# A change to a kernel

A Trainium2 kernel in raw Bass. Each change is traced through the code before it is run; then its result is given, and at the end why.

## The inputs

From the reference program:

~~~python
kernel_name = 'mk_gnn_resnorm_d4_gnn_r8_439c59'
~~~

The reference program's inputs, by name, type and shape:

~~~text
x: float32 [12500, 32]
src: int32 [400000]
dst: int32 [400000]
edge_attr_3: float32 [400000, 3]
edge_weight: float32 [400000]
node_vec1: float32 [12500, 1]
L0_gnn_w: float32 [4, 32, 32]
L0_gnn_fc_w: float32 [1, 64]
L0_gnn_fc_b: float32 [1]
L0_gnn_bias: float32 [32]
L1_gnn_W: float32 [32, 32]
L1_gnn_b: float32 [32]
L2_gnn_w1: float32 [1, 64]
L2_gnn_b1: float32 [64]
L2_gnn_w2: float32 [64, 384]
L2_gnn_b2: float32 [384]
L3_gnn_W1: float32 [32, 64]
L3_gnn_b1: float32 [64]
L3_gnn_W2: float32 [64, 32]
L3_gnn_b2: float32 [32]
~~~

## The kernel

This version passes the check below. Parts that the changes do not touch are left out, as marked.

~~~python
import concourse.bass as bass
import concourse.mybir as mybir
import numpy as np
from contextlib import ExitStack
from math import factorial, pi, sqrt
F32 = mybir.dt.float32
BF16 = mybir.dt.bfloat16
I32 = mybir.dt.int32
U8 = mybir.dt.uint8
ALU = mybir.AluOpType
ACT = mybir.ActivationFunctionType
AX = mybir.AxisListType
P = 128
# ... lines 14 to 22 left out
TE = E // P
HEADS = 4
# ... lines 25 to 29 left out
SLOTS = 4
GPS = 4
TPS = GPS * TILES_PER_GROUP
MAX_GROUPS = (E + W * (GROUP - 1)) // GROUP
ITERS = -(-MAX_GROUPS // (SLOTS * GPS))
STEPS = ITERS * SLOTS
NG = STEPS * GPS
NT = NG * TILES_PER_GROUP
# ... lines 38 to 48 left out
MC = 1 << LOGC
# ... lines 50 to 52 left out
XGPS = 2
# ... lines 54 to 88 left out
CM = HEADS * (F + 1) + 1
# ... lines 90 to 140 left out
def resnorm_gnn_kernel(nc, a, out):
    ctx = ExitStack()
    with ctx:
        def sb(name, shape, dt=F32):
            return ctx.enter_context(nc.sbuf_tensor(name, shape, dt))
        def sem(name):
            return ctx.enter_context(nc.semaphore(name))
        def dram(name, shape):
            return nc.dram_tensor(name, shape, F32, kind="Internal").ap()
# ... lines 150 to 163 left out
        arena = sb("arena", [P, W * CM + W * C0])
        acc = arena[:, 0:W * CM]
        tabx = arena[:, W * CM:W * CM + W * C0].rearrange("p (w c) -> p w c", c=C0)
        srcs = sb("srcs", [P, TE], I32)
        dsts = sb("dsts", [P, TE], I32)
        key_att = sb("key_att", [P, NT], BF16)
# ... lines 170 to 173 left out
        hot = sb("hot", [P, 2, TPS, P])
# ... lines 175 to 201 left out
        iota = sb("iota", [P, P])
        iotaw = iota[:, 0:W]
        ident = sb("ident", [P, P])
        identb = sb("identb", [P, P], BF16)
        ones = sb("ones", [P, P])
        before = sb("before", [P, P])
# ... lines 208 to 242 left out
        hotb = [hot[:, b, :, :].rearrange("p t n -> p (t n)").bitcast(BF16)[:, 0:TPS * P]
                .rearrange("p (t n) -> p t n", n=P) for b in range(2)]
        hotT = sb("hotT", [P, 2, TPS, P], BF16)
# ... lines 246 to 251 left out
        carry = hotT[0:HEADS, :, :, :].rearrange("p b t n -> p (b t n)").bitcast(F32)[:, 0:9 * QROWS]             .rearrange("p (c q) -> p c q", c=9)
        carried = sb("carried", [P, 2, HEADS])
        starts = hot[:, :, :, :].rearrange("p b t n -> p (b t n)").bitcast(BF16)[:, 0:M]
        red = sb("red", [P, 2, TPS, CR])
        am = sb("am", [P, TPS, HEADS])
        zz = sb("zz", [P, 2, TPS, HEADS])
        logit = sb("logit", [P, TPS, HEADS])
        msg = sb("msg", [P, TPS, CM])
# ... lines 260 to 265 left out
        prod = srcs[:, 0:4 * 640].bitcast(F32).rearrange("p (t r k) -> p t r k", t=TPS // 2, k=16)
# ... lines 267 to 271 left out
        w1row = sb("w1row", [9 * TPS, HID + 1])
        w1parts = sb("w1parts", [9 * TPS, 3, HID + 1], BF16)
        row_of = sb("row_of", [9 * TPS, 3, TPS])
        w1sel = sb("w1sel", [9 * TPS, TPS, HID + 1], BF16)
        w1tmp = hotT[0:9 * TPS, :, :, :].rearrange("p b t n -> p (b t n)").bitcast(F32)[:, 0:TPS * (HID + 1)] \
            .rearrange("p (t h) -> p t h", t=TPS)
        b1col = sb("b1col", [HID + 1, 1])
        w2raw = sb("w2raw", [HID + 1, 384])
# ... lines 280 to 287 stand in the diff
        fcw = sb("fcw", [P, 2 * F])
        vrow = sb("vrow", [P, 2, HEADS, F])
        gm = sb("gm", [P, 1, HEADS])
        fcb = sb("fcb", [P, 1])
        bias0 = sb("bias0", [P, F])
        w1T = sb("w1T", [F, F])
        bias1 = sb("bias1", [P, F])
        g3w1 = sb("g3w1", [F, H2])
# ... lines 296 to 305 left out
        def chunk_rows(s, c):
            size = XGPS * CHUNK_EDGES * 3 * c
            return srcs[:, s * size // 2:(s + 1) * size // 2].bitcast(BF16).rearrange("p (g c) -> p g c", g=XGPS)
        hotT_row = [hotT[:, b, :, :].rearrange("p t n -> p (t n)") for b in range(2)]
        yb = hot[:, :, :, :].rearrange("p b t n -> p (b t n)")[:, 0:2 * PW * P].rearrange("p (b w n) -> p b w n", b=2, w=PW)
        yT = srcs[:, 0:2 * PW * P].bitcast(F32).rearrange("p (b w n) -> p b w n", b=2, w=PW)
        hb = msg[:, :, :].rearrange("p t c -> p (t c)")[:, 0:2 * PW * H2].rearrange("p (b w c) -> p b w c", b=2, w=PW)
        hT = dsts[0:H2, 0:2 * PW * P].bitcast(F32).rearrange("p (b w n) -> p b w n", b=2, w=PW)
# ... lines 314 to 319 stand in the diff
        loaded = sem("loaded")
        consts = sem("consts")
        digits_hot = sem("digits_hot")
        digits_used = sem("digits_used")
        digits_kept = sem("digits_kept")
        digits_turned = sem("digits_turned")
        pairs_hot = sem("pairs_hot")
# ... lines 327 to 370 left out
        tab_sent = sem("tab_sent")
        pay_in = [sem(f"pay_in{s}") for s in range(SLOTS)]
        nbr_in = [sem(f"nbr_in{s}") for s in range(SLOTS)]
        rec_in = [sem(f"rec_in{s}") for s in range(SLOTS)]
        rec_out = [sem(f"rec_out{s}") for s in range(SLOTS)]
        gat_in = {p_: [sem(f"gat_in{p_}_{s}") for s in range(SLOTS)] for p_ in (0, 3)}
        att_in = [sem(f"att_in{s}") for s in range(SLOTS)]
# ... lines 378 to 383 stand in the diff
        am_ready = sem("am_ready")
        logit_ready = sem("logit_ready")
        prob_ready = sem("prob_ready")
        msg_ready = sem("msg_ready")
        dT_raw = sem("dT_raw")
        dT_ready = sem("dT_ready")
        hid_raw = sem("hid_raw")
# ... lines 391 to 424 left out
        def nbr_count(k, i):
            return (i + (k * ITERS + 1)) * 16
        def gat_count(pas, i):
            return i * (16 * TPS) + 16 * TPS
        PE_ENGINE, DVE_ENGINE, ACT_ENGINE = mybir.EngineType.PE, mybir.EngineType.DVE, mybir.EngineType.Activation
        def group_windows(eng, which, win_tab, n):
            _, (word,) = nc.values_load_multi_w_load_instructions(
                win_tab[0:1, bass.ds(n, 1)], engines=(which,), min_val=0, max_val=(1 << (WIN_BITS * GPS)) - 1,
# ... lines 433 to 447 left out
        def _(sp):
            def load(dst, src):
                sp.dma_start(dst, src).then_inc(loaded, 16)
            sp.dma_start(srcs[:, :], a["src"].rearrange("(p t) -> p t", p=P)).then_inc(keys_in, 16)
            sp.dma_start(dsts[:, :], a["dst"].rearrange("(p t) -> p t", p=P)).then_inc(keys_in, 16)
# ... lines 453 to 473 left out
            def send_table(k, dst, c):
                sp.wait_ge(tab_ready, k + 1)
                view = tabx[:, :, :].rearrange("p w c -> p (w c)")[:, 0:W * c].rearrange("p (w c) -> p w c", c=c)
                sp.dma_start(node_rows(dst), view).then_inc(tab_sent, 16)
            def chunk_number_loads(pas, numbers):
                size = SLOTS * XGPS
                with sp.Fori(0, KEY_ITERS) as i:
                    for r in range(RING):
                        first = i * (RING * size) + r * size
                        sp.to_reg(first)
                        sp.wait_ge(step_done, i * KEYS + (BASE[pas] + (r + 2 - RING) * SLOTS))
                        sp.dma_start(nbx[:, r, :], numbers[:, bass.ds(first, size)]).then_inc(nbx_in[r], 16)
            def spread_moves(k, c, keys, rows):
                rows_v = rows.rearrange("(n p g) c -> p n g c", p=P, g=XGPS)
                keys_v = keys.rearrange("(m b) c -> m (b c)", b=SLOTS)
                def key_load(m, r):
                    sp.dma_start(row_keys_in[r], keys_v[bass.ds(m, 1), :].to_broadcast([P, SLOTS * XGPS * XGROUP])).then_inc(row_key_landed[r], 16)
                def step(i, s, final):
                    n = i * KEYS + s
                    if not final and s % SLOTS == SLOTS - 1:
# ... lines 494 to 496 left out
                    sp.dma_start(rows_v[:, bass.ds(n, 1), :, :],
# ... lines 498 to 501 left out
                with sp.Fori(0, KEY_ITERS - 1) as i:
# ... lines 503 to 506 left out
            def record_round(i, first, final):
                for s in range(SLOTS):
# ... lines 509 to 512 left out
                    if not final:
                        sp.dma_start(nbr[:, s, :], ids_dst[:, bass.ds(i * (SLOTS * TPS) + s * TPS, TPS)]).then_inc(nbr_in[s], 16)
# ... lines 515 to 520 left out
            def edge_round(i, late_store, late_load, first=False, late_step=None):
                for s in range(SLOTS):
# ... lines 523 to 531 left out
                    if first:
                        sp.wait_ge(step_done, BASE[PASS_L2] + s + 1)
                    else:
                        sp.wait_ge(hot_ready, i * SLOTS + (BASE[PASS_L2] + s + 1 - SLOTS))
# ... lines 536 to 550 left out
            def neighbour_load(i, s):
                sp.dma_start(nbr[:, s, :], nbr_src[:, bass.ds(i * (SLOTS * TPS) + s * TPS, TPS)]).then_inc(nbr_in[s], 16)
# ... lines 553 to 594 left out
            for s in range(SLOTS):
                sp.wait_ge(staged_out[s], 16 * ITERS)
# ... lines 597 to 599 left out
        def _(pool):
# ... lines 601 to 616 left out
            g.tensor_copy(identb[:, :], ident[:, :]).then_inc(consts, 1)
# ... lines 618 to 691 left out
            def chunk_gather(k, pas, c, rows):
                for s in range(SLOTS):
                    pool.wait_ge(spread_out[s], 16 * XITERS * (k + 1))
                with pool.Fori(0, KEY_ITERS) as i:
                    for r in range(RING):
                        pool.wait_ge(nbx_in[r], i * 16 + (16 * k * KEY_ITERS + 16))
                        for s in range(SLOTS):
                            pool.wait_ge(sums_ready, i * KEYS + (SUMS_BASE[pas] + r * SLOTS + s + 1 - SLOTS))
# ... lines 700 to 708 left out
            def geometry(n, s, stage, first=False):
# ... lines 710 to 717 left out
                else:
                    pool.wait_ge(geo_ops, n * GEO_OPS + 2)
                    pool.nop(nofuse=True)
                    g.tensor_tensor(g_v[:, b, :, :, 8:16], tA, tB, ALU.subtract).then_inc(geo_ops, 1)
            def radial_gather():
                def step(i, s, gathers, geo, with_late=False, first_late=False):
                    n = i * SLOTS + s
                    s1, s2 = (s + 1) % SLOTS, (s + 2) % SLOTS
                    if gathers:
                        gather_step(PASS_L2, i + (s + 2) // SLOTS, s2, False, range(0, TPS // 2))
# ... lines 728 to 730 left out
                    if gathers:
                        gather_step(PASS_L2, i + (s + 2) // SLOTS, s2, False, range(TPS // 2, TPS))
# ... lines 733 to 740 left out
                with pool.Fori(1, LATE_ROUNDS) as i:
                    for s in range(SLOTS):
                        step(i, s, True, True, True)
                with pool.Fori(LATE_ROUNDS, ITERS - 1) as i:
                    for s in range(SLOTS):
                        step(i, s, True, True)
                for s in range(SLOTS):
                    step(ITERS - 1, s, s < SLOTS - 2, s < SLOTS - 1)
# ... lines 749 to 757 left out
        def _(act):
            s_ = nc.scalar
            roots = [0]
            def root(dst, src):
                roots[0] += 1
                act.wait_ge(sq_in, roots[0])
                s_.activation(dst, src, ACT.Sqrt).then_inc(sq_out, 1)
            act.sem_inc(step_done, SLOTS)
# ... lines 766 to 770 left out
            with nc.allow_non_contiguous_dma(reason="one key per row"):
# ... lines 772 to 784 left out
            def hold(part, log, first, ahead=1):
                set_count[0] += ahead
                act.wait_ge(operand_set, set_count[0])
                s_.copy(sort_held(part, log, first), first).then_inc(operand_held, 1)
# ... lines 789 to 825 left out
            for s in range(SLOTS):
                act.wait_ge(adst_out[s], 16 * ITERS)
# ... lines 828 to 831 left out
            for s in range(SLOTS):
                act.wait_ge(staged_out[s], 16 * ITERS)
            act.wait_ge(seg_stored, 16)
            def attention_loads(i, s):
                tiles = bass.ds(i * (SLOTS * TPS) + s * TPS, TPS)
                act.wait_ge(step_done, i * SLOTS + (BASE[PASS_ATT] + s + 1))
                act.dma_start(gat[:, s, :, :], staged_v[:, tiles, :]).then_inc(att_in[s], 16)
                act.dma_start(emax[:, s, :, :].rearrange("p t h -> p (t h)"),
# ... lines 840 to 861 stand in the diff
                attention_step(ITERS - 1, s, True)
            def spread_rows(k, c, keys, rows):
                c3 = 3 * c
                rows_v = rows.rearrange("(n p g) c -> p n g c", p=P, g=XGPS)
                keys_v = keys.rearrange("(m b) c -> m (b c)", b=SLOTS)
                def key_load(m, r):
                    act.dma_start(row_keys_in[r], keys_v[bass.ds(m, 1), :].to_broadcast([P, SLOTS * XGPS * XGROUP])).then_inc(row_key_landed[r], 16)
                def step(i, s, first, final):
# ... lines 870 to 874 left out
                    if k:
                        s_.copy(chunk_rows(slot, c), banks[:, 2 * (s % 2):2 * (s % 2) + 2, 0:CHUNK_EDGES * c3]).then_inc(spread_read, 1)
                        return
                    s_.copy(chunk_rows(slot, c)[:, 0, :], bank[2 * (s % 2)][:, 0:CHUNK_EDGES * c3]).then_inc(spread_read, 1)
                    act.wait_ge(spread_read, n + (k * XSTEPS + 3))
                    act.wait_ge(spread_half, n + 1)
                    act.dma_start(rows_v[:, bass.ds(n, 1), :, :],
                                  chunk_rows(slot, c).rearrange("p (a g) c -> p a g c", a=1)).then_inc(spread_out[slot], 16)
                    if not final and s % SLOTS == SLOTS - 1:
# ... lines 884 to 890 left out
                with act.Fori(1, KEY_ITERS - 1) as i:
# ... lines 892 to 895 left out
            def project(k, m, second):
                with act.Fori(0, BATCHES // 2) as j:
                    for b in range(2):
                        act.wait_ge(yT_raw, j * 2 + (k * BATCHES + b + 1))
                        s_.copy(yT[0:m, b, :, :].rearrange("p w n -> p (w n)"), turned[b][0:m, :]).then_inc(yT_ready, 1)
                    if second:
                        for b in range(2):
                            act.wait_ge(hT_raw, j * 2 + (b + 1))
                            s_.copy(hT[:, b, :, :].rearrange("p w n -> p (w n)"), turned[b][0:H2, :]).then_inc(hT_ready, 1)
# ... lines 905 to 911 left out
            def weight_parts(i, s):
                act.wait_ge(pay_in[s], pay_count(PASS_L2, i))
                three = payv(s, PASS_L2).rearrange("p t c -> p (t c)").bitcast(BF16).rearrange("p (t c) -> p t c", c=2 * REC)[:, :, 4:7]
                s_.copy(wparts[:, s % 2, :, :].rearrange("p (k a) t -> p k a t", a=3),
                        three.rearrange("p t (k a) -> p k a t", a=1).to_broadcast([P, 3, 3, TPS])).then_inc(parts_made, 1)
            def keep_sums(n, q, win):
                act.wait_ge(acc_summed, n * GPS + (q + 1))
                s_.copy(acc[:, bass.ds(win * C2, C2)], bank[0][:, q * C2:(q + 1) * C2]).then_inc(acc_kept, 1)
            def step_kept(n):
                act.wait_ge(acc_kept, n * GPS + (GPS + 1))
                act.sem_inc(step_done, 1)
            def radial_round(i, s, first, final):
                n = i * SLOTS + s
                b = s % 2
                wins = None if first else group_windows(act, ACT_ENGINE, win_dst, n - 2)
                act.wait_ge(dT_raw, n + 1)
                s_.copy(dT[:, :], bank[7][0:9 * TPS, 0:P // 2].bitcast(BF16)).then_inc(dT_ready, 1)
                if not final:
# ... lines 930 to 935 left out
                s_.copy(rx[:, b, :, 0:3], payv(s, PASS_L2)[:, :, 4:7])
                s_.copy(rx[:, b, :, 3:5], payv(s, PASS_L2)[:, :, 4:6])
                s_.copy(fT[:, b, :, 0:3, :], fv1)
                s_.copy(fT[:, b, :, 3:5, :], fv1[:, :, 0:2, :]).then_inc(geo_ready, 1)
                s_.copy(g_v[:, b, :, :, 0:8], fv1)
                s_.copy(g_s[:, b, :, 0:8], fv[:, :, 0:8]).then_inc(geo_ready, 1)
                if not first:
                    for q in range(GPS - 1):
                        keep_sums(n - 2, q, wins[q])
                act.wait_ge(hid_raw, n + 1)
                for c in range(2):
                    last = s_.activation(hid[:, b, 4 * c:4 * c + 4, :].rearrange("p t n -> p (t n)"),
                                         bank[5 + c][0:HID + 1, :], ACT.Relu, bias=b1col[:, :])
                last.then_inc(hid_ready, 1)
                if not first:
                    keep_sums(n - 2, 3, wins[3])
                for t in range(TPS):
                    last = s_.activation(hot[:, b, t, :], iota[:, :], ACT.Abs, bias=payv(s, PASS_L2)[:, t, 0:1], scale=-1.0)
# ... lines 954 to 957 left out
                s_.activation(hot[:, b, :, :], hot[:, b, :, :], ACT.Relu, bias=ones[:, 0:1], scale=-1.0).then_inc(hot_ready, 1)
            def last_sums(n):
                wins = group_windows(act, ACT_ENGINE, win_dst, n)
                for q in range(GPS):
                    keep_sums(n, q, wins[q])
# ... lines 963 to 967 left out
            with act.Fori(1, ITERS - 1) as i:
                for s in range(SLOTS):
                    radial_round(i, s, False, False)
            for s in range(SLOTS):
                radial_round(ITERS - 1, s, False, s == SLOTS - 1)
# ... lines 973 to 981 left out
        def _(pe):
            t_ = nc.tensor
            pe.wait_ge(consts, 1)
            def pair_counts():
                def step(n, b, tiles, first=False, last=False):
                    pe.wait_ge(pairs_hot, n + 1)
                    for t in range(tiles):
                        mm = t_.matmul(bank[0][0:W, 0:W], pair_hot[b][0][:, t, :], pair_hot[b][1][:, t, :],
# ... lines 990 to 994 left out
                with pe.Fori(0, (full - 1) // 2) as i:
# ... lines 996 to 999 left out
                t_.transpose(bank[1][0:W, 0:W], pairs[0], ident[0:W, 0:W]).then_inc(pairs_turned, 1)
            def source_counts():
                def step(n, b, first=False, last=False):
                    pe.wait_ge(digits_hot, n + 1)
                    for g_ in range(DSTEP):
                        mm = t_.matmul(bank[0][0:HIGH * DIGITS, 0:DIGITS * DIGITS],
# ... lines 1006 to 1010 left out
                with pe.Fori(0, (DSTEPS - 1) // 2 - 1) as i:
# ... lines 1012 to 1016 left out
                t_.matmul(bank[1][0:HIGH * DIGITS, 0:DIGITS], high_same[0:HIGH * DIGITS, :], digit_sum[0:HIGH * DIGITS, :],
                          start=True, stop=True).then_inc(digits_turned, 1)
            def window_tables(turn, lo, hi):
                pe.wait_ge(grouped, turn)
                t_.matmul(bank[2][0:W, 0:hi - lo], before[0:W, 0:W], wcount[0:W, lo:hi], start=True, stop=True).then_inc(ended, 1)
                pe.wait_ge(compared, turn)
                b = 0
                for k in range(lo, hi):
                    parts = gge[k].shape[1] // (P * 3)
                    q = gge[k].shape[1] // parts
                    for part in range(parts):
                        last = t_.matmul(bank[b][0:1, 0:q], ones[0:W, 0:1], gge[k][0:W, part * q:(part + 1) * q],
# ... lines 1029 to 1032 left out
            def sort_turns(k, first, second, log, rows, spacing):
                n = k * (TURNS + 2)
                half_blocks = (1 << log) // (2 * P)
                def turn(n, of):
                    for half in range(2):
                        pe.wait_ge(sorted_in, n + half + 1)
                        for b in range(half * half_blocks, (half + 1) * half_blocks):
                            last = t_.transpose(flat[:, b * P:(b + 1) * P], of[:, b * P:(b + 1) * P], ident[:, :])
# ... lines 1041 to 1053 left out
                for half in range(2):
                    pe.wait_ge(sorted_in, n + half + 1)
                    for b in range(half * half_blocks, (half + 1) * half_blocks):
                        lo = b // spacing * (spacing * P) + b % spacing
                        last = t_.transpose(flat[:, b * P:b * P + rows], cur[0:rows, lo:lo + (P - 1) * spacing + 1:spacing],
                                            ident[0:rows, 0:rows])
# ... lines 1060 to 1069 left out
            def segment_turns():
                size = QROWS * TILES_PER_GROUP * HEADS
                pe.wait_ge(seg_loaded, 16)
                for n, k in enumerate(reversed(range(BLOCKS))):
                    if n >= 4:
                        pe.wait_ge(seg_taken, n - 3)
                    for c in range(TILES_PER_GROUP * HEADS):
                        lo = n % 4 * 1024 + c * P
                        at = k * size + c
                        last = t_.transpose(flat[0:QROWS, lo:lo + P], arena[:, at:at + (QROWS - 1) * 8 + 1:8], ident[:, :])
                    last.then_inc(seg_turned, 1)
                pe.wait_ge(ends_made, 1)
                for c in range(4):
                    last = t_.transpose(bank[0][0:HEADS, c * P:c * P + QROWS], ends4[0:QROWS, c, :], ident[0:QROWS, 0:QROWS])
                last.then_inc(ends_turned, 1)
                pe.wait_ge(ends_made, 2)
                for c in range(2):
                    last = t_.transpose(bank[1][0:QROWS, c * HEADS:(c + 1) * HEADS], carry[:, 7 + c, :], ident[0:HEADS, 0:HEADS])
                last.then_inc(ends_turned, 1)
                pe.wait_ge(seg_taken, BLOCKS + 1)
                for k in range(BLOCKS):
                    if k >= 4:
                        pe.wait_ge(seg_taken, BLOCKS + 1 + k - 3)
                    for j in range(TILES_PER_GROUP):
                        for h in range(HEADS):
                            lo = k % 4 * 1024 + j * 512 + h * QROWS
                            at = k * (HEADS * GROUP) + h * GROUP + j
                            last = t_.transpose(flat[:, lo:lo + QROWS], arena[0:QROWS, at:at + (P - 1) * 2 + 1:2],
                                                ident[0:QROWS, 0:QROWS])
                    last.then_inc(seg_turned, 1)
            segment_turns()
            def group_sums(hots, rows, where, groups):
                tiles = TPS // groups
                for q in range(groups):
                    for h in range(tiles):
                        t = q * tiles + h
                        last = t_.matmul(where(q), hots[:, t, :], rows(t), start=(h == 0), stop=(h == tiles - 1))
                last.then_inc(sums_ready, 1)
# ... lines 1108 to 1114 stand in the diff
                pe.wait_ge(hotT_ready, n + 1)
                flat = nodesp[:, :, :, :].rearrange("p w k c -> p (w k c)")
                for t in range(TPS):
                    last = t_.matmul(bank[6][:, 12 * t:12 * t + 12], hotT[:, s % 2, t, :],
# ... lines 1119 to 1126 stand in the diff
                if more:
                    att_transposes(n + 1, (s + 1) % SLOTS)
                if not first:
                    att_sums(n - 1, (s - 1) % SLOTS)
                if more:
                    att_nodes(n + 1, (s + 1) % SLOTS)
            att_transposes(0, 0)
            att_nodes(0, 0)
            for s in range(SLOTS):
                att_step(0, s, s == 0, True)
            with pe.Fori(1, ITERS - 1) as i:
                for s in range(SLOTS):
                    att_step(i, s, False, True)
            for s in range(SLOTS):
                att_step(ITERS - 1, s, False, s < SLOTS - 1)
            att_sums(STEPS - 1, SLOTS - 1)
            def project(k, m, w_, mo, second):
                with pe.Fori(0, BATCHES // 2) as j:
                    for b in range(2):
                        pe.wait_ge(y_ready, j * 2 + (k * BATCHES + b + 1))
                        pe.nop(nofuse=True)
                        for w in range(PW):
                            last = t_.transpose(turned[b][0:m, w * P:(w + 1) * P], yb[:, b, w, 0:m], ident[:, :])
                        last.then_inc(yT_raw, 1)
                    for b in range(2):
                        pe.wait_ge(yT_ready, j * 2 + (k * BATCHES + b + 1))
                        for w in range(PW):
                            last = t_.matmul(bank[4 + b][:, w * mo:(w + 1) * mo], yT[0:m, b, w, :], w_, start=True, stop=True)
                        last.then_inc(z_ready, 1)
                    if second is not None:
                        for b in range(2):
                            pe.wait_ge(h_ready, j * 2 + (b + 1))
                            pe.nop(nofuse=True)
                            for w in range(PW):
                                last = t_.transpose(turned[b][0:H2, w * P:(w + 1) * P], hb[:, b, w, :], ident[:, :])
                            last.then_inc(hT_raw, 1)
                        for b in range(2):
                            pe.wait_ge(hT_ready, j * 2 + (b + 1))
                            for w in range(PW):
                                last = t_.matmul(bank[6 + b][:, w * F:(w + 1) * F], hT[:, b, w, :], second, start=True, stop=True)
                            last.then_inc(z_ready, 1)
            def spread_rows(k, c, win_tab):
                c3 = 3 * c
                tabs = acc[:, 0:W * c3 // 2].bitcast(BF16)
                with pe.Fori(0, XITERS) as i:
                    for s in range(SLOTS):
# ... lines 1173 to 1175 left out
                        wins = pair[s % 2 * XGPS:(s % 2 + 1) * XGPS]
                        pe.wait_ge(spread_hot, n + (k * XSTEPS + SLOTS + 1))
                        pe.wait_ge(spread_read, n + (k * XSTEPS + 1))
                        for q in range(XGPS):
                            for j in range(CHUNK_EDGES):
                                last = t_.matmul(bank[2 * (s % 2) + q][:, j * c3:(j + 1) * c3],
                                                 hotT_row[s % 2][:, q * XGROUP + j:(q + 1) * XGROUP:CHUNK_EDGES],
                                                 tabs[:, bass.ds(wins[q] * c3, c3)], start=True, stop=True)
                        last.then_inc(spread_raw, 1)
            def collect_rows(k, c, base):
                c3 = 3 * c
                with pe.Fori(0, XITERS) as i:
                    for s in range(SLOTS):
                        pe.wait_ge(hot_ready, i * SLOTS + (base + s + 1))
                        pe.wait_ge(chunks_in[s], i * 32 + (32 * k * XITERS + 32))
                        rows = chunk_rows(s, c)
                        group_sums(hotb[s % 2],
# ... lines 1193 to 1198 left out
            def weight_rows(n, s):
                pe.wait_ge(parts_made, n + 1)
                pe.nop(nofuse=True)
                t_.transpose(bank[7][0:9 * TPS, 0:P // 2].bitcast(BF16),
                             wparts[:, s % 2, :, :].rearrange("p k t -> p (k t)"), identb[:, :]).then_inc(dT_raw, 1)
            def hidden(n, half):
                pe.wait_ge(dT_ready, n + 1)
                for t in range(4 * half, 4 * half + 4):
                    last = t_.matmul(bank[5 + t // 4][0:HID + 1, (t % 4) * P:(t % 4 + 1) * P],
# ... lines 1208 to 1210 left out
            def radial_sums(n, s, q, win):
                where = bank[0][:, q * C2:(q + 1) * C2]
                if q == 0:
                    pe.wait_ge(hot_ready, n + (BASE[PASS_L2] + 1))
# ... lines 1215 to 1217 left out
                t_.matmul(where, ident[:, :], acc[:, bass.ds(win * C2, C2)], start=True, stop=False)
                for t in range(TILES_PER_GROUP * q, TILES_PER_GROUP * (q + 1)):
                    last = t_.matmul(where, hot[:, s % 2, t, :], red[:, s % 2, t, 8:CR], start=False,
                                     stop=t == TILES_PER_GROUP * (q + 1) - 1)
                last.then_inc(acc_summed, 1)
            def radial_step(i, s, first, more):
                n = i * SLOTS + s
                wins = None if first else group_windows(pe, PE_ENGINE, win_dst, n - 1)
                for p in range(TPS // 2):
# ... lines 1227 to 1229 left out
                    for h in range(2):
                        last = t_.matmul(bank[1 + 2 * (p % 2) + h][:, 0:384], hid_rows[:, s % 2, 2 * p + h, :], w2rows[:, :],
                                         start=True, stop=True)
                    last.then_inc(r_ready, 1)
                    if more and p == 0:
                        weight_rows(n + 1, (s + 1) % SLOTS)
                    if more and p == 2:
                        hidden(n + 1, 0)
                    if not first and p > 0:
                        radial_sums(n - 1, (s - 1) % SLOTS, p - 1, wins[p - 1])
                    if more and p == 3:
                        hidden(n + 1, 1)
                    if not first and p == 3:
                        radial_sums(n - 1, (s - 1) % SLOTS, 3, wins[3])
# ... lines 1244 to 1249 left out
            with pe.Fori(1, ITERS - 1) as i:
                for s in range(SLOTS):
                    radial_step(i, s, False, True)
            for s in range(SLOTS):
                radial_step(ITERS - 1, s, False, s < SLOTS - 1)
            wins = group_windows(pe, PE_ENGINE, win_dst, STEPS - 1)
            for q in range(GPS):
                radial_sums(STEPS - 1, SLOTS - 1, q, wins[q])
# ... lines 1258 to 1263 left out
        def _(dve):
# ... lines 1265 to 1287 left out
            v.memset(msg[:, :, CM - 1:CM], 1.0).then_inc(fill_set, 1)
# ... lines 1289 to 1312 left out
            def source_counts():
# ... lines 1314 to 1324 left out
                def step(n, b):
# ... lines 1326 to 1332 left out
                    v.tensor_tensor(
# ... lines 1334 to 1336 left out
                        ALU.is_equal).then_inc(digits_hot, 1)
# ... lines 1338 to 1481 left out
            def chunk_keys(k, cur):
                n_ = M // CHUNK_EDGES
                first = cur.bitcast(I32)[:, 0:M:CHUNK_EDGES]
                key, tmp = chunkA[:, 0:n_].bitcast(I32), chunkA[:, n_:MC].bitcast(I32)
# ... lines 1486 to 1641 left out
            def source_list():
# ... lines 1643 to 1662 left out
                v.tensor_copy(gm[:, 0, 0:1], iota[:, 0:1]).then_inc(listed, 1)
# ... lines 1664 to 1673 left out
            def id_list():
                key = sortA[:, 0:TE].bitcast(I32)
# ... lines 1676 to 1689 left out
            def edge_list(k, ends, others, key_tab, numbers):
# ... lines 1691 to 1701 left out
                v.tensor_copy(gm[:, 0, 0:1], iota[:, 0:1]).then_inc(row_keys_made, 1)
# ... lines 1703 to 1722 left out
            for h in range(HEADS):
# ... lines 1724 to 1730 left out
                v.tensor_copy(gm[:, 0, 0:1], iota[:, 0:1]).then_inc(whr_used, 1)
# ... lines 1732 to 1743 left out
            for k in range(PARTS):
# ... lines 1745 to 1760 left out
                v.tensor_tensor(ch_part[:, :, 2], ch_rest, ch_part[:, :, 1], ALU.subtract)
# ... lines 1762 to 1770 left out
                v.tensor_copy(gm[:, 0, 0:1], iota[:, 0:1]).then_inc(chunk_made, 1)
# ... lines 1772 to 1792 left out
            edge_list(0, srcs, dsts, key_src, from_src)
            edge_list(1, dsts, srcs, key_dst, from_dst)
            dve.wait_ge(row_keys_sent, 32)
            dve.sem_inc(row_keys_made, 1)
            def segment_max():
# ... lines 1798 to 1834 left out
                v.tensor_copy(gm[:, 0, 0:1], iota[:, 0:1]).then_inc(ends_made, 1)
# ... lines 1836 to 1860 left out
                v.tensor_copy(gm[:, 0, 0:1], iota[:, 0:1]).then_inc(seg_taken, 1)
# ... lines 1862 to 1869 left out
                v.tensor_copy(gm[:, 0, 0:1], iota[:, 0:1]).then_inc(seg_done, 1)
# ... lines 1871 to 1873 left out
            def steps(step):
                with dve.Fori(0, XITERS - 1) as i:
                    for s in range(SLOTS):
                        step(i, s, True)
                for s in range(SLOTS):
                    step(XITERS - 1, s, s < SLOTS - 1)
            def after(i, s):
                return i + (s + 1) // SLOTS, (s + 1) % SLOTS
            lanes_p = bank[7][:, 0:P]
            def place_lanes():
# ... lines 1884 to 1889 stand in the diff
                                       key.rearrange("p (t a) -> p t a", a=1).to_broadcast([P, TPS, P]),
                                       ALU.is_equal)
            def add_sums(wins, c, where, base, n):
                dve.drain()
                dve.wait_ge(sums_ready, n + (base + 1))
                for q, win in enumerate(wins):
                    if q:
                        dve.drain()
                    dst = acc[:, bass.ds(win * c, c)]
                    last = v.tensor_tensor(dst, dst, where(q), ALU.add)
                last.then_inc(step_done, 1)
# ... lines 1901 to 1904 left out
            v.tensor_tensor(nodeam[:, :, :], nodeam[:, :, :], nodesp[:, :, 0, :], ALU.subtract)
            dve.drain()
            v.tensor_copy(nodesp[:, :, 1, :], nodeam[:, :, :])
            dve.drain()
            v.tensor_tensor(nodesp[:, :, 2, :], nodeam[:, :, :], nodesp[:, :, 1, :], ALU.subtract)
            dve.wait_ge(seg_stored, 16)
            v.memset(acc[:, :], 0.0)
            dve.drain()
            def att_sums(n, s, wins):
# ... lines 1914 to 1940 stand in the diff
                v.tensor_tensor(msg[:, :, 0:CM - 1].rearrange("p t (h c) -> p t h c", h=HEADS),
# ... lines 1942 to 1950 stand in the diff
                for s in range(SLOTS):
                    att_step(i, s, 2, True)
            for s in range(SLOTS):
                att_step(ITERS - 1, s, 2, s < SLOTS - 2)
            for s in range(SLOTS - 2, SLOTS):
                att_sums(STEPS - SLOTS + s, s, windows(win_att, STEPS - SLOTS + s))
            dve.drain()
            def spread_rows(k, c):
# ... lines 1959 to 1964 left out
                v.tensor_tensor(rest, tab(c), parts[:, :, 0, :], ALU.subtract)
# ... lines 1966 to 1968 left out
                v.tensor_tensor(parts[:, :, 2, :], rest, parts[:, :, 1, :], ALU.subtract)
                dve.drain()
                def row_hot(i, s):
# ... lines 1972 to 1974 left out
                    v.tensor_scalar(hotT_row[s % 2], row_key_in[s], lanes[:, 0:1], None, ALU.is_equal).then_inc(spread_hot, 1)
# ... lines 1976 to 1981 left out
                if k:
                    with dve.Fori(0, KEY_ITERS) as i:
                        for s in range(KEYS):
                            row_hot(i, s)
                else:
# ... lines 1987 to 1990 left out
                    with dve.Fori(1, KEY_ITERS) as i:
# ... lines 1992 to 1999 left out
            def collect_rows(c, key_tab, win_tab, base):
                c3 = 3 * c
                pair = []
                def step(i, s, more):
                    n = i * SLOTS + s
                    if more:
                        i1, s1 = after(i, s)
                        one_hot(key_tab, i1, s1, hotb[s1 % 2]).then_inc(hot_ready, 1)
# ... lines 2008 to 2010 left out
                place_lanes()
                one_hot(key_tab, 0, 0, hotb[0]).then_inc(hot_ready, 1)
# ... lines 2013 to 2020 left out
            def project(k, make_y, take_z, take_h=None):
                zs = BATCHES * k
                with dve.Fori(0, BATCHES // 2) as j:
# ... lines 2024 to 2037 left out
            def batch(flat, w, c):
                return flat[:, bass.ds(w * c, PW * c)]
# ... lines 2040 to 2046 left out
            def layernorm():
# ... lines 2048 to 2052 left out
                v.tensor_tensor(x[:, :, :], x[:, :, :], each(st1[:, :], F), ALU.subtract)
# ... lines 2054 to 2063 left out
            a0 = accv(CM)
            sums = a0[:, :, 0:CM - 1].rearrange("p w (h c) -> p w h c", h=HEADS)[:, :, :, F]
            v.tensor_scalar(asrc[:, :, :], sums, 0.0, None, ALU.is_equal)
# ... lines 2067 to 2070 left out
            v.tensor_copy(dis[:, :], a0[:, :, CM - 1])
            dve.drain()
            def y0(w, b):
                return v.tensor_tensor(
                    yb[:, b, :, :].rearrange("p w (h c) -> p w h c", h=HEADS),
                    batch(acc, w, CM).rearrange("p (w c) -> p w c", c=CM)[:, :, 0:CM - 1]
# ... lines 2077 to 2219 left out
            v.tensor_copy(gm[:, 0, 0:1], iota[:, 0:1]).then_inc(tab_ready, 1)
# ... lines 2221 to 2223 left out
def kernel(**inputs):
# ... lines 2225 to 2230 left out
    for name in _INS:
        arr = _np.asarray(inputs[name])
        key = name
        if name == 'L1_gnn_W':
            arr, key = arr.T, 'L1_WT'
        arr = _np.ascontiguousarray(arr)
        arrays[f"in_{key}"] = arr
        args[key] = nc.dram_tensor(f"in_{key}", arr.shape, _mybir.dt.from_np(arr.dtype), kind="ExternalInput").ap()
# ... lines 2239 to 2242 left out
~~~

## The check

Each version is built for the chip and then run in the instruction-level simulator with its race detector on. The run must end, and the outputs must be finite and agree with the reference within bounds. A version can fail by a data race, a semaphore race, a deadlock, NaN or inf, wrong values, a read of memory that it has not written, or a refusal by the build. The simulator fills memory that was never written with NaN and refuses most reads of bytes that still belong to an earlier tile.

## Change 1, to the kernel above

~~~diff
--- before.py
+++ after.py
@@ -280,8 +280,8 @@
         w2rows = sb("w2rows", [P, 384])
         w2p = w2rows[0:HID + 1, :]
         w2t = sb("w2t", [HID + 1, 64])
-        hot4 = [hot[:, b, :, :] for b in range(2)] + [
-            srcs[:, b * TPS * P:(b + 1) * TPS * P].bitcast(F32).rearrange("p (t n) -> p t n", n=P) for b in range(2)]
+        hot_pairs = [srcs[:, b * TPS * P // 2:(b + 1) * TPS * P // 2].bitcast(BF16).rearrange("p (t n q) -> p t n q", n=P, q=2)
+                     for b in range(SLOTS)]
         wh = sb("wh", [P, F])
         whr = tabx[:, :, :].rearrange("p w c -> p (w c)")[:, 0:F * F].rearrange("p (f o) -> p f o", o=F)
         vtmp = tabx[:, :, :].rearrange("p w c -> p (w c)")[:, F * F:2 * F * F].rearrange("p (f o) -> p f o", o=F)
@@ -314,6 +314,8 @@
         banks = ctx.enter_context(nc.psum_tensor("banks", [P, 8, 512], F32))
         flat = banks[:, :, :].rearrange("p k n -> p (k n)")
         bank = [banks[:, b, :] for b in range(8)]
+        lane_pairs = bank[5][:, 0:P].bitcast(BF16).rearrange("p (n q) -> p n q", q=2)
+        turned_hots = bank[4].bitcast(BF16)
         prob = bank[7][:, P:P + TPS * HEADS].rearrange("p (t h) -> p t h", t=TPS)
         turned = [banks[:, 2 * b:2 * b + 2, :].rearrange("p k n -> p (k n)")[:, 0:PW * P] for b in range(2)]
         keys_in = sem("keys_in")
@@ -378,6 +380,7 @@
         staged_out = [sem(f"staged_out{s}") for s in range(SLOTS)]
         step_done = sem("step_done")
         hot_ready = sem("hot_ready")
+        hot_wide = sem("hot_wide")
         sums_ready = sem("sums_ready")
         tp_done = sem("tp_done")
         hotT_ready = sem("hotT_ready")
@@ -840,22 +843,32 @@
                               max_tiles[:, bass.ds(i * (SLOTS * TPS * HEADS) + s * TPS * HEADS, TPS * HEADS)]).then_inc(att_in[s], 16)
             def attention_transposes(n, s):
                 act.wait_ge(tp_done, n + 1)
-                for b in range(2):
-                    last = s_.copy(hotT[:, s % 2, 4 * b:4 * b + 4, :].rearrange("p t n -> p (t n)"), bank[4 + b])
-                last.then_inc(hotT_ready, 1)
-            def attention_step(i, s, final):
+                s_.copy(hotT[:, s % 2, :, :].rearrange("p t n -> p (t n)"), turned_hots).then_inc(hotT_ready, 1)
+            def widen(n, s, behind):
+                act.wait_ge(hot_ready, n + 1)
+                if behind:
+                    act.wait_ge(sums_ready, n - 1)
+                s_.copy(hot[:, s % 2, :, :].rearrange("p (t q) n -> p t q n", q=2),
+                        hot_pairs[s % SLOTS].rearrange("p t n q -> p t q n")).then_inc(hot_wide, 1)
+            def attention_step(i, s, final, behind=True):
                 n = i * SLOTS + s
+                more = not (final and s == SLOTS - 1)
+                if more:
+                    act.wait_ge(am_ready, n + 1)
+                    attention_transposes(n + 1, s + 1)
                 act.wait_ge(logit_ready, n + 1)
                 s_.activation(prob[:, :, :], logit[:, :, :], ACT.Exp).then_inc(prob_ready, 1)
-                if not (final and s == SLOTS - 1):
-                    act.wait_ge(am_ready, n + 1)
-                    attention_transposes(n + 1, s + 1)
+                if more:
+                    widen(n + 1, s + 1, behind)
                 if not (final and s >= 2):
                     attention_loads(i + (s + 2) // SLOTS, (s + 2) % SLOTS)
             attention_loads(0, 0)
             attention_loads(0, 1)
             attention_transposes(0, 0)
-            with act.Fori(0, ITERS - 1) as i:
+            widen(0, 0, False)
+            for s in range(SLOTS):
+                attention_step(0, s, False, s > 0)
+            with act.Fori(1, ITERS - 1) as i:
                 for s in range(SLOTS):
                     attention_step(i, s, False)
             for s in range(SLOTS):
@@ -1108,7 +1121,7 @@
             def att_transposes(n, s):
                 pe.wait_ge(hot_ready, n + 1)
                 for t in range(TPS):
-                    last = t_.transpose(bank[4 + t // 4][:, (t % 4) * P:(t % 4 + 1) * P], hot4[s][:, t, :], ident[:, :])
+                    last = t_.transpose(turned_hots[:, t * P:(t + 1) * P], hot_pairs[s][:, t // 2, :, t % 2], identb[:, :])
                 last.then_inc(tp_done, 1)
             def att_nodes(n, s):
                 wins = group_windows(pe, PE_ENGINE, win_att, n)
@@ -1119,8 +1132,9 @@
                                      flat[:, bass.ds(wins[t // TILES_PER_GROUP] * 12, 12)], start=True, stop=True)
                 last.then_inc(am_ready, 1)
             def att_sums(n, s):
+                pe.wait_ge(hot_wide, n + 1)
                 pe.wait_ge(msg_ready, n + 1)
-                group_sums(hot4[s], lambda t: msg[:, t, :],
+                group_sums(hot[:, s % 2, :, :], lambda t: msg[:, t, :],
                            lambda q: bank[2 * (s % 2) + q // 2][:, (q % 2) * CM:(q % 2 + 1) * CM], GPS)
             def att_step(i, s, first, more):
                 n = i * SLOTS + s
@@ -1884,6 +1898,19 @@
                 dve.drain()
                 v.tensor_copy(lanes_p, iota[:, :])
                 dve.drain()
+            def place_lane_pairs():
+                staged_pairs = hot[:, 0, 0, :]
+                dve.drain()
+                v.tensor_copy(staged_pairs.bitcast(BF16).rearrange("p (n q) -> p n q", q=2),
+                              iota[:, :].rearrange("p (n a) -> p n a", a=1).to_broadcast([P, P, 2]))
+                dve.drain()
+                v.tensor_copy(bank[5][:, 0:P], staged_pairs)
+                dve.drain()
+            def one_hot_pairs(i, s):
+                key = key_att[:, bass.ds(i * (SLOTS * TPS) + s * TPS, TPS)]
+                return v.tensor_tensor(hot_pairs[s], lane_pairs.rearrange("p (a n) q -> p a n q", a=1).to_broadcast([P, TPS // 2, P, 2]),
+                                       key.rearrange("p (t a q) -> p t a q", a=1, q=2).to_broadcast([P, TPS // 2, P, 2]),
+                                       ALU.is_equal)
             def one_hot(key_tab, i, s, dst):
                 key = key_tab[:, bass.ds(i * (SLOTS * TPS) + s * TPS, TPS)]
                 return v.tensor_tensor(dst, lanes_p.rearrange("p (a n) -> p a n", a=1).to_broadcast([P, TPS, P]),
@@ -1914,27 +1941,35 @@
                 add_sums(wins, CM, lambda q: bank[2 * (s % 2) + q // 2][:, (q % 2) * CM:(q % 2 + 1) * CM], 0, n)
             def att_step(i, s, behind, more):
                 n = i * SLOTS + s
-                if more:
-                    s2 = (s + 2) % SLOTS
-                    one_hot(key_att, i + (s + 2) // SLOTS, s2, hot4[s2]).then_inc(hot_ready, 1)
                 if behind == 2:
                     wins = windows(win_att, n - 2)
+                def add(q):
+                    dst = acc[:, bass.ds(wins[q] * CM, CM)]
+                    return v.tensor_tensor(dst, dst, bank[2 * (s % 2) + q // 2][:, (q % 2) * CM:(q % 2 + 1) * CM], ALU.add)
                 dve.wait_ge(am_ready, n + 1)
                 v.tensor_reduce(am[:, :, :], bank[6][:, 0:12 * TPS].rearrange("p (t k c) -> p t c k", k=3, c=HEADS),
                                 AX.X, ALU.add)
+                if behind == 2:
+                    dve.wait_ge(sums_ready, n - 1)
+                    add(0)
                 dve.drain()
                 dve.wait_ge(att_in[s], i * 32 + 32)
                 v.tensor_tensor(zz[:, 0, :, :], am[:, :, :], gat[:, s, :, F + 1:C0], ALU.add)
                 v.tensor_tensor(zz[:, 1, :, :], am[:, :, :], emax[:, s, :, :], ALU.add)
+                if behind == 2:
+                    add(1)
                 dve.drain()
                 both = zz[:, :, :, :].rearrange("p a t h -> p (a t h)")
                 v.scalar_tensor_tensor(both, both, 0.2, both, ALU.mult, ALU.max)
-                dve.drain()
-                v.tensor_tensor(logit[:, :, :], zz[:, 0, :, :], zz[:, 1, :, :], ALU.subtract)
-                dve.drain()
-                v.tensor_scalar(logit[:, :, :], logit[:, :, :], 0.0, None, ALU.min).then_inc(logit_ready, 1)
                 if behind == 2:
-                    att_sums(n - 2, s - 2, wins)
+                    add(2)
+                dve.drain()
+                v.tensor_tensor(logit[:, :, :], zz[:, 0, :, :], zz[:, 1, :, :], ALU.subtract).then_inc(logit_ready, 1)
+                if behind == 2:
+                    add(3).then_inc(step_done, 1)
+                if more:
+                    one_hot_pairs(i + (s + 2) // SLOTS, (s + 2) % SLOTS).then_inc(hot_ready, 1)
+                dve.drain()
                 if behind:
                     dve.wait_ge(sums_ready, n)
                 dve.wait_ge(prob_ready, n + 1)
@@ -1942,9 +1977,9 @@
                                 gat[:, s, :, 0:F + 1].rearrange("p t (a c) -> p t a c", a=1).to_broadcast([P, TPS, HEADS, F + 1]),
                                 prob[:, :, :].rearrange("p t (h a) -> p t h a", a=1).to_broadcast([P, TPS, HEADS, F + 1]),
                                 ALU.mult).then_inc(msg_ready, 1)
-            place_lanes()
+            place_lane_pairs()
             for s in range(2):
-                one_hot(key_att, 0, s, hot4[s]).then_inc(hot_ready, 1)
+                one_hot_pairs(0, s).then_inc(hot_ready, 1)
             for s in range(SLOTS):
                 att_step(0, s, min(s, 2), True)
             with dve.Fori(1, ITERS - 1) as i:
~~~

### Trace

**1. The hunks, in order.**
- `hot4` goes. `hot_pairs` comes: four BF16 views of `srcs[:, 0:2048]`, 512 words each.
- New PSUM views: `lane_pairs` in bank 5 (128 words) and `turned_hots` (all of bank 4 as 1024 BF16).
- New semaphore `hot_wide`.
- ACT: one copy of `turned_hots` into `hotT`. New `widen` from `hot_pairs` to `hot[:, s % 2]`. `attention_transposes(n + 1)` moves above the `logit_ready` wait. The first round is peeled.
- PE: BF16 transposes into bank 4. `att_sums` also waits on `hot_wide` and reads `hot[:, s % 2]`.
- DVE: `place_lane_pairs` and `one_hot_pairs`. The four adds into `acc` are spread through the step, the one-hot moves later, and the `min` with 0 is dropped.

**2. Shapes and legality.** GPS is 4, and the uses of `hid` and `rx` give TPS = 8. One pair slot is 8·128/2 = 512 words = 1024 BF16 = t 4, n 128, q 2, so four slots fill 2048 words. `prod` already uses 2560 words of `srcs`, so they fit. The transpose of tile t reads `hot_pairs[s][:, t // 2, :, t % 2]` (128 elements, step 2) with `identb`, and writes 128 contiguous BF16 at t·256 bytes. The run is even in length and starts on a 4-byte boundary, which is where the Trainium skill's PSUM page says a 2-byte transpose lands each element at its own address. Bank 5 is filled by a DVE copy of fp32 words, so no narrow PSUM write is made. These operands are legal.

**3. Writers of the new names.** `place_lane_pairs` writes `hot[:, 0, 0, :]` as BF16 pairs, drains, and copies the words to bank 5. The copy has fp32 words on both sides, and words made of two BF16 values 0..127 pass as ordinary numbers. `one_hot_pairs` comes after a drain. ACT's `widen(0, 0, False)` overwrites `hot[:, 0]` only after `hot_ready` 1, hence after staging. Who last used `srcs[:, 0:1024]`, now written before step 0, stands in left-out lines.

**4. Can `hot` be overwritten while PE reads it?** `widen(n + 1)` writes the slot of tile step n−1 and waits `sums_ready` for (n+1)−1 = n, so sums 0..n−1 are finished. At n = 0 the flag is False, and slot 1 has no earlier reader in this loop. At n = 1, `widen(2)` waits `sums_ready` 1, so sums 0 are finished. At the end, `final and s == SLOTS - 1` skips a widen beyond STEPS−1. The order is held.

**5. Is a `hot_pairs` slot free when rewritten?** DVE step n writes pairs n+2, the slot of n−2. It has waited `sums_ready` n−1, and PE sums n−2 waited `hot_wide` n−1, so ACT has read the slot. PE transposes n−2 come earlier in PE order. Steps 0 and 1 write slots 2 and 3 for the first time.

**6. The adds.** At n = 2, `sums_ready` 1 precedes `add(0)`, and drains separate `add(0)`, `add(1)`, `add(2)` and `add(3)`, so repeated windows are safe. PE sums n reuse the banks of n−2 only after `msg_ready` n+1, which follows `add(3)` in DVE's order and a drain. Banks 0..3 are guarded.

**7. Deadlock.** Step 0: ACT posts `hotT_ready` 1, PE posts `am_ready` 1, ACT needs `tp_done` 2, which needs `hot_ready` 2, posted before the loop. DVE posts `logit_ready` 1, ACT posts `prob_ready` 1, and `widen(1)` needs `hot_ready` 2. PE `att_sums(0)` in step 1 needs `hot_wide` 1 and `msg_ready` 1. In a middle step, `widen(n + 1)` needs sums n−1, which need `hot_wide` n from ACT step n−2 and `msg_ready` n from DVE step n−1. No cycle shows.

**8. The moved ACT copy: what else did its old place order?** Bank 6 has a single copy. PE writes it in `att_nodes(n)`, and DVE reads it with `v.tensor_reduce(am[:, :, :], bank[6][:, 0:12 * TPS]...`. What keeps `att_nodes(n + 1)` off the reduce of step n?

`att_nodes(n + 1)` has one wait, `pe.wait_ge(hotT_ready, n + 2)`. In the old code ACT posted that after `act.wait_ge(logit_ready, n + 1)`, and `logit_ready` n+1 follows the reduce of step n. That was the chain back to the DVE read.

In the new code the order is `act.wait_ge(am_ready, n + 1)`, then `attention_transposes(n + 1, s + 1)`, and only then `act.wait_ge(logit_ready, n + 1)`. `am_ready` n+1 is PE's own increment for writing bank 6; it says the reduce may start, not that it ended.

**9. Other edges to that reduce.** By hand at n = 0. PE: nodes 0 write bank 6, `am_ready` becomes 1, then `att_transposes(1)` waits `hot_ready` 2, already met by the two one-hots before DVE's loop. `att_sums` is skipped by `first`. `att_nodes(1)` waits `hotT_ready` 2. ACT sees `am_ready` 1 and `tp_done` 2, copies bank 4 and posts `hotT_ready` 2. DVE sees `am_ready` 1 and starts its reduce. Nothing from DVE after that point reaches PE or ACT before PE writes bank 6 again. ACT's earlier `attention_loads` were issued before nodes 0 existed, so their `step_done` waits cannot cover it.

A middle trip, n = 10: PE additionally waits `hot_wide` 10 (ACT step 8) and `msg_ready` 10 (DVE step 9), both before the reduce of step 10. `hot_ready` 12 is posted in DVE step 9 as well. The last write, `att_nodes(STEPS - 1)`, has the same gap. All lines of the PE functions here are printed or in the diff, so no hidden wait remains.

**10. What the gap amounts to.** The 96 columns of bank 6 are read by DVE and written by PE with no order between them. The skill's PSUM page asks for a semaphore guard by bank and quadrant for two engines, and warns that overlap raises a collision. The reduce is short and ACT's copy of 1024 elements is long, so the values may often survive, but duration is not an order.

**11. Remaining places.** `hotT` slot reuse: `tp_done` n+2 follows nodes n−1 in PE order, and matmuls complete in order. Bank 4: transposes n+1 follow nodes n, which waited for ACT's copy. `logit` is rewritten after `prob_ready` n, so the exp has read it. Dropping `min` matters only if a logit exceeds its maximum, for instance on padding edges whose values are set in left-out lines; real edges give values near or below 0.

**12. Weighing.** Most of the new buffering is well guarded. The unordered pair on bank 6 is present from step 0 in every round, and a race detector that follows semaphores should report it before any output is compared. The dropped `min` and the earlier use of `srcs` are lesser, unseen risks. The forecast is a data race between DVE's `tensor_reduce` of bank 6 and PE's next `att_nodes`.

Verdict before the run: it fails with a data race (chance of passing: 10 in 100).

### Result

The version failed with a data race.

~~~text
PsumBankConflict: PSUM bank conflict (core 0): PE WRITE(banks) and the earlier DVE READ(banks) both use PSUM bank 6, partitions 0-31, and nothing orders them: the earlier instruction is DVE instruction #5682 and engine PE is only synchronized with DVE instructions through #5681.
Prior Instruction I-21666 : DVE TensorReduce wait:S[am_ready]>=1 out=[dt.float32@am_set:[[32, 128], [1, 32]]] in=[dt.float32@banks_set+3072:[[4096, 128], [12, 8], [1, 4], [4, 3]]] op=AluOpType.add axis=AxisListType.X 
Current Instruction I-10965 :  PE Matmult out=[dt.float32@banks_set+3072:[[4096, 128], [1, 12]]] in=[dt.bfloat16@nodesp_set:R[PE_tmp_10963][[1176, 128], [1, 12]], dt.bfloat16@hotT_set+1024:[[2048, 128], [1, 128]]] start_tensor_calc=True stop_tensor_calc=True tile_size=(128, 128) tile_position=(0, 0) 
~~~

## Trying a fix

Steps 8 and 9 of the trace found this fault. The message's PE write of 12 columns is a matmul of `att_nodes`, and DVE #5682, waiting `am_ready` 1, is step 0's reduce; PE knows DVE only through #5681. The repair can let PE wait for a DVE increment later than that reduce, while the early ACT copy stays.

~~~diff
--- before.py
+++ after.py
@@ -1144,4 +1144,5 @@
                     att_sums(n - 1, (s - 1) % SLOTS)
                 if more:
+                    pe.wait_ge(logit_ready, n + 1)
                     att_nodes(n + 1, (s + 1) % SLOTS)
             att_transposes(0, 0)
~~~

`logit_ready` n+1 is posted by the subtract, which a drain separates from the reduce of step n, so bank 6 has been read. That subtract needs only `am_ready` n+1, sums n-2 and loads, all earlier in PE's order, so no cycle arises. The next increment needs `am_ready` n+2, which follows the new wait. The dropped `min` on padding edges and left-out users of `srcs` remain the risks; they weigh less than the closed chain. Chance of passing: 82 in 100.

The patched version passed the check.

The run confirms the order on bank 6 and shows no second fault in the simulator; the patched version was not run on a chip. The patch cures the fault and keeps ACT's early copy. It orders more than the reduce: nodes n+1 now wait for the subtract too and, from step 2 on, for `add(0)` to `add(2)`. Forecast: "and loads, all earlier in PE's order": the gat and emax loads are DMAs issued by ACT, outside PE's order, and in DVE's order `prob_ready` n also precedes the subtract.

## Why change 1 failed

The deciding rule is in the message and in the Trainium skill's PSUM page: two engines on one bank and quadrant need an order between them. Before the change, ACT posted `hotT_ready` for the next nodes only after its `logit_ready` wait, so DVE had finished the reduce. A chip could be harmed, through `PSUM_COLLISION` and wrong data, or sums overwritten before they are read. Not run.

The trace in hindsight. The forecast of a data race was right, and for the true cause: steps 8 and 9 hold.

Step 2: "the uses of `hid` and `rx` give TPS = 8". Only the `hid` lines give it (two halves of four tiles); the `rx` lines fix no tile count. The value 8 is right, and the message's `[12, 8]` agrees.

Step 9: "All lines of the PE functions here are printed or in the diff, so no hidden wait remains" claims too much. `att_nodes` calls `group_windows`, and the lines after its printed start are left out (433 to 447). The message shows that nothing there orders PE behind the reduce.

Steps 3 and 11 left the earlier use of `srcs` and the dropped `min` open on left-out lines. The patched version keeps both, so neither fails this check. Its run ended, so no deadlock of the kind that step 7 looked for occurs in the simulator.

To carry over. When a copy is moved ahead of a wait on its engine, list every buffer that the old wait protected through the copy's own increment, such as a single-buffered PSUM bank that a third engine reads, and find another edge for each.
